# A change to a kernel

A Trainium2 kernel in raw Bass. Each change is traced through the code before it is run; then its result is given, and at the end why.

## The inputs

The reference program's inputs, by name, type and shape:

~~~text
x: float32 [4, 256, 256]
ctx_768: float32 [4, 4096, 192]
mask_BxS2_bf1: bool [4, 4096]
mask_BxS_bf1: bool [4, 256]
L0_xattn_Wq: float32 [256, 256]
L0_xattn_Wk: float32 [192, 256]
L0_xattn_Wv: float32 [192, 256]
L0_xattn_Wo: float32 [256, 256]
L0_attn_Wq: float32 [256, 512]
L0_attn_Wk: float32 [256, 512]
L0_attn_Wv: float32 [256, 512]
L0_attn_Wo: float32 [512, 256]
L0_ffn_gate_W: float32 [8, 256]
L0_ffn_gate_b: float32 [8]
L0_ffn_wi_W: float32 [1024, 256]
L0_ffn_wi_b: float32 [1024]
L0_ffn_wo_W: float32 [256, 1024]
L0_ffn_wo_b: float32 [256]
L0_ffn_lora_A: float32 [8, 4, 256]
L0_ffn_lora_B: float32 [8, 1024, 4]
L1_xattn_Wq: float32 [256, 128]
L1_xattn_Wk: float32 [192, 128]
L1_xattn_Wv: float32 [192, 256]
L1_xattn_W_film_in: float32 [256, 512]
L1_xattn_b_film_in: float32 [512]
L1_xattn_W_film_out: float32 [256, 512]
L1_xattn_b_film_out: float32 [512]
L1_xattn_g_norm_in: float32 [256]
L1_xattn_b_norm_in: float32 [256]
L1_xattn_g_norm_out: float32 [256]
L1_xattn_b_norm_out: float32 [256]
L1_xattn_g_ffn: float32 [256]
L1_xattn_b_ffn: float32 [256]
L1_xattn_W1: float32 [256, 1024]
L1_xattn_b1: float32 [1024]
L1_xattn_W2: float32 [1024, 256]
L1_xattn_b2: float32 [256]
L1_xattn_log_dt: float32 [256]
L1_xattn_A_re: float32 [256, 64]
L1_xattn_A_im: float32 [256, 64]
L1_xattn_C_re: float32 [256, 64]
L1_xattn_C_im: float32 [256, 64]
L1_xattn_D_skip: float32 [256]
L1_xattn_mod_gate: float32 []
L1_attn_Wq: float32 [256, 256]
L1_attn_bq: float32 [256]
L1_attn_Wk: float32 [256, 256]
L1_attn_bk: float32 [256]
L1_attn_Wv: float32 [256, 256]
L1_attn_bv: float32 [256]
L1_attn_Wp: float32 [256, 256]
L1_attn_bp: float32 [256]
L1_ffn_weight: float32 [256, 256]
L1_ffn_bias: float32 [256]
L1_ffn_delta_w: float32 [256, 8]
L1_ffn_delta_act: float32 [1]
~~~

## The kernel

This version passes the check below. Parts that the changes do not touch are left out, as marked.

~~~python
from contextlib import ExitStack, nullcontext
import numpy as np
import concourse.bass as bass
from concourse import mybir
F32 = mybir.dt.float32
BF16 = mybir.dt.bfloat16
I32 = mybir.dt.int32
U8 = mybir.dt.uint8
ALU = mybir.AluOpType
ACT = mybir.ActivationFunctionType
AX = mybir.AxisListType
NB, T, D, NK, CD = 4, 256, 256, 4096, 192
# ... lines 13 to 25 left out
        self.sem, self.step, self.n, self.values, self.counted = sem, step, 0, {}, False
    def up(self, key=None):
        self.n += self.step
        if key is not None:
            assert not self.counted or self.values[key] == self.n, key
            self.values[key] = self.n
        return self.sem, self.step
    def at(self, key):
        return self.sem, self.values[key] if self.counted else 1
    def now(self):
        return self.sem, self.n
    def restart(self):
        self.n, self.counted = 0, True
class Slots:
    def __init__(self, aps):
        self.aps, self.where = aps, {}
        self.restart()
    def restart(self):
        n = len(self.aps)
        self.i, self.until, self.held = -1, [()] * n, [False] * n
    def take(self, key, *until, hold=False):
        n = len(self.aps)
        i = next(k % n for k in range(self.i + 1, self.i + 1 + n) if not self.held[k % n])
        free, self.until[i], self.held[i] = self.until[i], until, hold
        self.i = i
        self.where[key] = i
        return self.aps[i], free
    def release(self, key, *until):
        i = self.where[key]
        self.until[i], self.held[i] = until, False
    def at(self, key):
        return self.aps[self.where[key]]
# ... lines 58 to 66 left out
def woven(lengths, lag=0, depth=2):
    n, r, order = len(lengths), 0, []
    at = [0] * n
    while any(at[k] <= lengths[k] - 1 for k in range(n)):
        for k in range(n):
            ended = at[k] >= lengths[k]
            if ended or r < k * lag or k >= depth and at[k - depth] < lengths[k - depth]:
                continue
            order.append((k, at[k]))
            at[k] += 1
        r += 1
    return order
def mm(e, o, l, r, st, sp):
    return e.matmul(o, l, r, start=st, stop=sp, skip_group_check=True)
def acopy(e, o, i):
    return e.activation(o, i, ACT.Copy)
# ... lines 83 to 85 left out
def build(nc, dr, spec, out):
    ctx = ExitStack()
    with ctx:
        sigs = []
        held = {}
        def sig(name, step=1):
            s = Sig(ctx.enter_context(nc.semaphore(name)), step)
            sigs.append(s)
            return s
# ... lines 95 to 97 left out
        def sbt(c, name, shape, dt=F32):
            names[0] += 1
            return c.enter_context(nc.sbuf_tensor(f"{name}_{names[0]}", shape, dt))
# ... lines 101 to 113 left out
        X = sbt(ctx, "X", [128, 2 * NB, 256])
# ... lines 115 to 118 left out
        R = [ctx.enter_context(nc.psum_tensor(f"R{i}", [128, 1024], F32)) for i in range(3)]
        B2 = [ctx.enter_context(nc.psum_tensor(f"B{i}", [128, 512], F32)) for i in range(2)]
        t_const, cst = pack(ctx, "const")
        ident = cst["ident"]
        LC, LX = dsig("const"), dsig("x")
        FN = {k: sig("stage_end_" + k) for k in ("tensor", "vector", "scalar", "gpsimd")}
        def xrows(b):
            return X[:, 2 * b:2 * b + 2, :]
        def dram_rows(ap):
            return ap.rearrange("(a p) d -> p a d", p=128)
        def tr(e, o, i):
            n = i.shape[0]
            return e.transpose(o, i, ident[0:n, 0:n])
# ... lines 132 to 137 left out
        def norm_stats(e, i, src, S, key):
            for k in range(2):
                e.bn_stats(LNst[:, i, k, :], src[:, k, :]).then_inc(*S.up())
            e.wait_ge(*S.now())
            for k in range(2):
                e.bn_aggr(LNmv[:, i, k, :], LNst[:, i, k, :]).then_inc(*S.up())
            e.wait_ge(*S.now())
            e.tensor_scalar(LNve[:, i, :], LNmv[:, i, :, 1], 1e-5, None, ALU.add).then_inc(*S.up(key))
        def norm_root(e, i):
            return e.tensor_tensor(LNrs[:, i, :], LNve[:, i, :], cst["nhalf"], ALU.pow)
        def norm_apply(e, i, src, dst, S, key):
            for k in range(2):
                ins = e.tensor_scalar(dst[:, k, :], src[:, k, :], LNmv[:, i, k, 0:1], LNrs[:, i, k:k + 1], ALU.subtract, ALU.mult)
            ins.then_inc(*S.up(key))
# ... lines 152 to 157 left out
        def two(ap, a=2):
            return ap.rearrange("p (a t) -> p a t", a=a)
        def row2(v, n=256):
            return v.rearrange("p (o n) -> p o n", o=1).broadcast_to([128, 2, n])
# ... lines 162 to 673 left out
        def stage_hla(c):
# ... lines 675 to 685 left out
            def place(s):
                if s < 6:
                    return ("norm", "xt", "q", "k", "kn", "vn")[s], None
                if s < 26:
                    return "abcde"[(s - 6) % 5], (s - 6) // 5
                return ("f", "out", "add")[s - 26], 3
# ... lines 692 to 796 left out
            def scalar(e):
                for b, s in order:
                    XT, QT, WT, KN, VN, UT, UN, OT = (nb[nm, b % 2] for nm in ("XT", "QT", "WT", "KN", "VN", "UT", "UN", "OT"))
# ... lines 800 to 883 left out
        def stage_moe(c, x1a):
# ... lines 885 to 887 left out
            LG = [sbt(c, f"LG{i}", [128, 2, 40]) for i in range(2)]
            MXX = [sbt(c, f"MXX{i}", [128, 2, 8]) for i in range(2)]
            LM = [sbt(c, f"LM{i}", [128, 2, 32]) for i in range(2)]
# ... lines 891 to 900 left out
            M, V, S, NP, GZ, LW = sig("moe_product"), sig("moe_vector"), sig("moe_inter"), sig("moe_root"), sig("moe_zero"), dsig("w_moe")
# ... lines 902 to 1002 left out
            def scalar(e):
                for kind, *at in plan:
# ... lines 1005 to 1016 left out
                    elif kind == "s4d" and at[0] == "chunk":
                        ch, part = at[1:]
# ... lines 1019 to 1050 left out
            def vector(e):
# ... lines 1052 to 1072 left out
                for kind, *at in plan:
# ... lines 1074 to 1110 left out
                            e.tensor_copy(Z["w1"][0:64, :], Z["dr"][0:64, :]).then_inc(*V4.up())
                            e.tensor_scalar(Z["w1"][64:128, :], Z["di"][64:128, :], -1.0, None, ALU.mult).then_inc(*V4.up())
                            e.tensor_scalar(Z["w2"][0:64, :], Z["di"][0:64, :], -1.0, None, ALU.mult).then_inc(*V4.up())
                            e.tensor_scalar(Z["w2"][64:128, :], Z["dr"][64:128, :], -1.0, None, ALU.mult).then_inc(*V4.up("w2"))
                    elif kind == "s4d" and at[0] == "chunk":
                        ch, part = at[1:]
# ... lines 1117 to 1124 left out
                            e.tensor_tensor(bf["V"], bf["co"], bf["e"], ALU.mult).then_inc(*V4.up(("V", ch)))
# ... lines 1126 to 1141 left out
                    elif kind == "moe":
                        b, s = at
                        i = b % 2
                        xb, lg, mx, lm = xrows(b), LG[i], MXX[i], LM[i]
# ... lines 1146 to 1180 left out
            def gpsimd(e):
# ... lines 1182 to 1184 left out
                for kind, *at in plan:
# ... lines 1186 to 1188 left out
                    elif kind == "s4d" and at[0] == "chunk" and at[2] in (0, 1):
                        ch, part = at[1:]
# ... lines 1191 to 1214 left out
        def stage_x1a(c, x1a):
# ... lines 1216 to 1218 left out
            K1, MRT = OV[:, 0:NK], OV[:, NK:NK + NK // 2].bitcast(BF16)
            SC = [sbt(c, f"SC{i}", [128, 2, NK]) for i in range(2)]
# ... lines 1221 to 1223 left out
            AT = [sbt(c, f"AT{i}", [128, 4, 128]) for i in range(2)]
            QT = [sbt(c, f"QT{i}", [128, 256]) for i in range(2)]
            MV = sbt(c, "MV", [128, 2 * NB, 2])
            RSD = sbt(c, "RSD", [128, 2 * NB])
            XN = sbt(c, "XN", [128, 2, 256])
            XT = two(AT[0][:, :, :].rearrange("p a b -> p (a b)"))
# ... lines 1230 to 1232 left out
            SM = [sbt(c, f"SM{i}", [128, 2, 4]) for i in range(3)]
            ON1, NG1 = sbt(c, "ON1", [128, 1]), sbt(c, "NG1", [128, 1])
            ONB = sbt(c, "ONB", [128, 128], BF16)
            FI = [sbt(c, f"FI{i}", [1, 4], I32) for i in range(2)]
# ... lines 1237 to 1241 left out
            FLAG, NMAX, SUM, REC = range(4)
            NP = 4 * NB
            M, S, V, G = sig("x1_product"), sig("x1_copy"), sig("x1_select"), sig("x1_sum")
# ... lines 1245 to 1248 left out
            def place(p):
                return p // 4, p % 4 // 2, p % 2
# ... lines 1251 to 1264 left out
            def tensor(e):
# ... lines 1266 to 1286 left out
                def scores(p, ch):
                    b, k, hp = place(p)
                    cs = slice(ch * 512, ch * 512 + 512)
                    ps, free = ring.take(("s", p, ch), (S, ("sc", p, ch)))
                    for sg, kk in free:
                        e.wait_ge(*sg.at(kk))
                    if p % 4 == 0:
                        if ch == 0:
                            e.wait_ge(*S.at(("q", b)))
                            e.wait_ge(*MRD.at(b))
                        e.wait_ge(*KC1.at((b, ch)))
                    for n in range(2):
                        r = 32 * (2 * hp + n)
                        mm(e, ps[:, n * 512:n * 512 + 512], ONB[r:r + 1, :], MRT[r:r + 1, cs], True, False)
                    for n in range(2):
                        rows = slice(32 * (2 * hp + n), 32 * (2 * hp + n) + 32)
                        ins = mm(e, ps[:, n * 512:n * 512 + 512], QT[b % 2][rows, 128 * k:128 * k + 128], K1[rows, cs], False, True)
                    ins.then_inc(*M.up(("s", p, ch)))
                def turn(m, g):
                    ps, free = bank.take(("t", m, g), (S, ("t", m, g)))
                    for sg, k in free:
                        e.wait_ge(*sg.at(k))
                    if g == 0:
                        e.wait_ge(*summed(2 * m + 1))
                    for i in range(4):
                        ins = tr(e, ps[:, i * 128:i * 128 + 128], ACC[m % 2][:, (4 * g + i) * 128:(4 * g + i) * 128 + 128])
                    ins.then_inc(*M.up(("t", m, g)))
# ... lines 1314 to 1348 left out
            def scalar(e):
# ... lines 1350 to 1368 left out
                def turned(m, g):
                    if g >= 2 or m > 0:
                        e.wait_ge(*M.at(("c", m, g - 2) if g >= 2 else ("c", m - 1, g + 6)))
                    if (m, g) == (0, 0):
                        e.wait_ge(*M.at(("q", 0)))
                    if g == 4 and query(2 * m + 5) is not None:
                        e.wait_ge(*M.at(("q", query(2 * m + 5))))
                    e.wait_ge(*M.at(("t", m, g)))
                    acopy(e, AT[g % 2][:, :, :], two(bank.at(("t", m, g))[:, :], 4)).then_inc(*S.up(("t", m, g)))
# ... lines 1378 to 1408 left out
            def vector(e):
# ... lines 1410 to 1418 left out
                def mask(b):
# ... lines 1420 to 1435 left out
                    e.tensor_scalar(SM[p % 3][:, h, NMAX:NMAX + 1], t8[:, 0:1], -RS, None, ALU.mult).then_inc(*V.up(("nm", p, h)))
# ... lines 1437 to 1444 left out
                def check(p):
                    sc, t8, fi = SC[p % 2], T8[p % 2], FI[p % 2]
# ... lines 1447 to 1463 left out
                def select(p, h):
                    pm = PM[(2 * p + h) % 3]
                    e.scalar_tensor_tensor(pm[:, :], SC[p % 2][:, h, :], T8[p % 2][:, h, 31:32], pm[:, :], ALU.is_ge, ALU.mult,
                                           accum_out=SM[p % 3][:, h, SUM:SUM + 1]).then_inc(*V.up(("sel", p, h)))
                def add(p, h):
                    sm, acc = SM[p % 3], ACC[place(p)[1]]
                    rc = sm[:, h, REC:REC + 1]
# ... lines 1471 to 1486 left out
                e.tensor_scalar(RSD[:, :], MV[:, :, 1], 1e-5, None, ALU.add).then_inc(*QV.up("ve"))
# ... lines 1488 to 1511 left out
            def gpsimd(e):
# ... lines 1513 to 1515 left out
                for p in range(NP):
                    b, k, hp = place(p)
                    for h in range(2):
# ... lines 1519 to 1521 left out
                        rc = sm[:, h, REC:REC + 1]
# ... lines 1523 to 1572 left out
        def stage_x1b(c, late):
# ... lines 1574 to 1578 left out
            nb = {}
# ... lines 1580 to 1584 left out
            M, V, S, G, LC1 = sig("x1b_product"), sig("x1b_vector"), sig("x1b_copy"), sig("x1b_pool"), dsig("w_x1c")
            order = woven([14] * NB)
# ... lines 1587 to 1698 left out
            def vector(e):
# ... lines 1700 to 1704 left out
                for b, s in order:
                    i = b % 2
                    XN, FI, FO, u, CT2, XF, YF, TA, XQ, HN = (nb[nm, i] for nm in ("XN", "FI", "FO", "u", "CT2", "XF", "YF", "TA", "XQ", "HN"))
                    xb = xrows(b)
# ... lines 1709 to 1717 left out
                    elif s in (2, 3):
                        nm, dst = (("fin", FI), ("fout", FO))[s - 2]
# ... lines 1720 to 1730 left out
                    elif s == 5:
# ... lines 1732 to 1736 left out
                        e.wait_ge(*G.at(("yi", b)))
                        link(YF[:, im, :], YF[:, im, :], XQ, ALU.add, ("yf", b))
                    elif s == 6:
                        e.wait_ge(*M.at(("y", b)))
                        e.wait_ge(*G.at(("sk", b)))
                        e.tensor_tensor(u, two(bank.at(("y", b))[:, :]), CT2, ALU.add).then_inc(*V.up(("y", b)))
                        e.wait_ge(*G.at(("fout", b, 1)))
# ... lines 1744 to 1746 left out
                    elif s == 7:
                        e.wait_ge(*V.at(("xq", b)))
                        norm_stats(e, i, XQ, V, ("ve2", b))
                        e.wait_ge(*G.at(("rs2", b)))
                        norm_apply(e, i, XQ, HN, V, ("hn", b))
                    elif s == 8:
                        e.wait_ge(*V.at(("hn", b)))
                        e.tensor_tensor(HN, HN, row2(w["gf"]), ALU.mult).then_inc(*V.up())
                        link(HN, HN, row2(w["bf"]), ALU.add, ("hb", b))
                    elif s == 12:
                        e.wait_ge(*M.at(("h", b)))
                        e.tensor_tensor(XQ, two(bank.at(("h", b))[:, :]), XQ, ALU.add).then_inc(*V.up(("h", b)))
# ... lines 1759 to 1761 left out
                        e.wait_ge(*G.at(("rs3", b)))
                        norm_apply(e, i, XQ, HN, V, ("ho", b))
                    elif s == 13:
                        e.wait_ge(*V.at(("ho", b)))
                        e.tensor_tensor(HN, HN, row2(w["go"]), ALU.mult).then_inc(*V.up())
                        e.wait_ge(*G.at(("xb", b)))
                        link(xb, xb, HN, ALU.add, ("x", b))
            def gpsimd(e):
                for b, s in order:
                    i = b % 2
                    FI, FO, u, CT2, XF, YF = (nb[nm, i] for nm in ("FI", "FO", "u", "CT2", "XF", "YF"))
                    if s in (0, 1, 7, 12):
                        q = (0, 1, 7, 12).index(s)
                        e.wait_ge(*V.at((f"ve{q}", b)))
                        norm_root(e, i).then_inc(*G.up((f"rs{q}", b)))
                    elif s in (2, 3):
                        nm, dst = (("fin", FI), ("fout", FO))[s - 2]
                        e.wait_ge(*V.at((nm, b)))
                        for h in range(2):
                            part = dst[:, :, 256 * h:256 * h + 256]
                            e.tensor_scalar(part, part, w["mg"], 1.0, ALU.mult, ALU.mult if h else ALU.add).then_inc(*G.up((nm, b, h)))
                    elif s == 5:
                        e.wait_ge(*S.at(("xf", b)))
                        e.tensor_tensor(YF[:, im, :], XF[:, re, :], KF[:, im, :], ALU.mult).then_inc(*G.up(("yi", b)))
                        e.wait_ge(*M.at(("fout", b)))
                        e.tensor_tensor(CT2, u, row2(w["Dsk"]), ALU.mult).then_inc(*G.up(("sk", b)))
                    elif s == 13:
                        e.wait_ge(*V.at(("ho", b)))
                        e.tensor_tensor(xrows(b), xrows(b), row2(w["bo"]), ALU.add).then_inc(*G.up(("xb", b)))
            def sync(e):
                load(e, "x1c", t_x1c, LC1)
                for nm, (t, _) in late.items():
                    load(e, nm, t, LL[nm])
# ... lines 1795 to 1998 stand in the diff
            nb = {}
            for i in range(NB):
                for nm, sh in (("XN", [128, 2, 256]), ("XT", [128, 2, 256]), ("CQ", [128, 2, 256]), ("PW", [128, 2, 256]),
                               ("AM", [128, 2, 8]), ("SCL", [128, 2, 8]), ("RCP", [128, 2, 8]), ("MK", [128, 2, 8])):
                    nb[nm, i] = sbt(c, f"{nm}{i}", sh)
            WT = sbt(c, "WT", [128, 2, 256])
            EDA = sbt(c, "EDA", [128, 1])
            EDW = sbt(c, "EDW", [128, 16])
            M, V, S, NP = sig("q_product"), sig("q_vector"), sig("q_copy"), sig("q_root")
            order = [("w", s) for s in range(1, 5)] + woven([6] * NB, depth=NB)
            def tensor(e):
                for b, s in order:
                    if s == 4:
# ... lines 2012 to 2016 left out
                        transposes(e, ps, nb["CQ", i]).then_inc(*M.up(("xt", b)))
                    elif s == 5:
# ... lines 2019 to 2021 left out
                        e.wait_ge(*S.at(("xt", b)))
# ... lines 2023 to 2026 left out
            def scalar(e):
                e.wait_ge(*LL["qf"].at("qf"))
                for src, dst in (("da", EDA), ("dw", EDW)):
                    e.activation(dst[:, :], w[src], ACT.Tanh, scale=4.0).then_inc(*S.up())
                    e.wait_ge(*S.now())
                    e.activation(dst[:, :], dst[:, :], ACT.Exp, scale=0.5 * LN2).then_inc(*S.up(src))
                for b, s in order:
                    if s == 4:
                        e.wait_ge(*M.at(("xt", b)))
                        dst = WT if b == "w" else nb["XT", b]
                        acopy(e, dst[:, :, :], two(bank.at(("xt", b))[:, :])).then_inc(*S.up(("xt", b)))
            def vector(e):
# ... lines 2039 to 2047 left out
                for b, s in order:
                    i = 0 if b == "w" else b
                    XN, AM, SCL, RCP, MK, CQ, PW = (nb[nm, i] for nm in ("XN", "AM", "SCL", "RCP", "MK", "CQ", "PW"))
# ... lines 2051 to 2056 left out
                    elif s == 1:
                        if b == "w":
                            e.wait_ge(*LL["qf"].at("qf"))
# ... lines 2060 to 2101 left out
                    elif s == 5:
                        xb = xrows(b)
# ... lines 2104 to 2112 left out
                        e.tensor_tensor(xrows(b), xrows(b), row2(w["bias"]), ALU.add).then_inc(*NP.up(("x", b)))
# ... lines 2114 to 2120 left out
        LL = {nm: dsig("w_" + nm) for nm in ("a1", "qf")}
        KM1, KC1, KLD = sig("x1_key_product"), sig("x1_key_copy"), dsig("kernel")
        CT1 = [dsig(f"x1_ct{i}") for i in range(2)]
        OV = sbt(ctx, "OV", [128, 6144])
# ... lines 2125 to 2148 left out
        def vector(e):
            for n, st in enumerate(stages):
                st["vector"](e)
                if n < len(stages) - 1:
                    stage_end(e, "vector", n)
# ... lines 2154 to 2182 left out
def host_layout(I):
    f = np.float32
    z = lambda *s: np.zeros(s, f)
    def rows(wm, parts):
        k, n = wm.shape
        o = z(128, k // parts, n)
        o[:parts] = wm.reshape(k // parts, parts, n).transpose(1, 0, 2)
        return o
    def bcast(v):
        return np.repeat(v.reshape(1, -1), 128, axis=0)
    def padheads(wm):
        k = wm.shape[0]
        o = z(k, 16, 32)
        o[:, :, :16] = wm.reshape(k, 16, 16)
        return o.reshape(k, 512)
    def padrows(wm):
        n = wm.shape[1]
        o = z(16, 32, n)
        o[:, :16] = wm.reshape(16, 16, n)
        return o.reshape(512, n)
# ... lines 2203 to 2205 left out
    DA = np.where(df >= 0, gam ** np.maximum(df, 0), 0.0).astype(f)
    DM = np.where(df >= 1, gam ** np.maximum(df, 0), 0.0).astype(f)
    E17 = z(128, 128)
    for j in range(4):
        E17[32 * j + 16, 32 * j:32 * j + 32] = 1.0
    B16 = np.kron(np.eye(8, dtype=f), np.ones((16, 16), f))
    freq = 2 * np.pi * (g + 0.5) / 512.0
    Fm = np.concatenate([np.cos(np.outer(g, freq)), -np.sin(np.outer(g, freq))], axis=1).astype(f)
    Gm = (np.concatenate([np.cos(np.outer(freq, g)), -np.sin(np.outer(freq, g))], axis=0) * (4.0 / 512.0)).astype(f)
# ... lines 2215 to 2228 stand in the diff
    half = np.concatenate([np.ones((64, 1), f), np.zeros((64, 1), f)])
    packs["s4d"] = dict(ldt=bcast(I["L1_xattn_log_dt"]), Are=dup(I["L1_xattn_A_re"]), Aim=dup(I["L1_xattn_A_im"]),
                        Cre=dup(I["L1_xattn_C_re"]), Cim=dup(I["L1_xattn_C_im"]), q4=half * f(0.25), qpi=half * f(0.5 * np.pi),
                        lv=bcast(np.arange(16, dtype=f)), lu=bcast(16 * np.arange(16, dtype=f)), hpi=np.full((128, 1), 0.5 * np.pi, f))
    packs["x0"] = dict(Wq=rows(I["L0_xattn_Wq"], 128), Wk=rows(I["L0_xattn_Wk"], 96), Wv=rows(I["L0_xattn_Wv"], 96),
                       Wo=rows(padrows(I["L0_xattn_Wo"]), 128), E17=E17, B16=B16)
    packs["hla"] = dict(Wq=rows(I["L0_attn_Wq"], 128), Wk=rows(I["L0_attn_Wk"], 128), Wv=rows(I["L0_attn_Wv"], 128),
                        Wo=rows(I["L0_attn_Wo"], 128), DA=np.concatenate([DA, DA[:, :128]], axis=1),
# ... lines 2237 to 2245 left out
    x1 = {k: I["L1_xattn_" + k] for k in ("Wq", "Wk", "Wv", "W_film_in", "b_film_in", "W_film_out", "b_film_out", "g_norm_in",
                                          "b_norm_in", "g_norm_out", "b_norm_out", "g_ffn", "b_ffn", "W1", "b1", "W2", "b2",
                                          "D_skip", "mod_gate")}
    packs["x1a"] = dict(Wq=rows(x1["Wq"], 128), Wk=rows(x1["Wk"], 96))
    packs["x1b"] = dict(Wv=rows(x1["Wv"], 96), fin=rows(x1["W_film_in"], 128), finb=bcast(x1["b_film_in"]),
                        fout=rows(x1["W_film_out"], 128), foutb=bcast(x1["b_film_out"]), gi=bcast(x1["g_norm_in"]),
                        mg=bcast(x1["mod_gate"].reshape(1)), F=rows(Fm, 128), Gi=rows(Gm, 128))
    packs["x1c"] = dict(bi=bcast(x1["b_norm_in"]), go=bcast(x1["g_norm_out"]), bo=bcast(x1["b_norm_out"]), gf=bcast(x1["g_ffn"]),
# ... lines 2254 to 2266 stand in the diff
    for name, items in packs.items():
        off, views, cols = 0, {}, []
        for k, a in items.items():
            a = np.ascontiguousarray(a, f)
            views[k] = (off, a.shape[1:])
            off += int(np.prod(a.shape[1:]))
            cols.append(a.reshape(128, -1))
        arrays["pk_" + name] = np.ascontiguousarray(np.concatenate(cols, axis=1))
# ... lines 2275 to 2291 left out
~~~

## The check

Each version is built for the chip and then run in the instruction-level simulator with its race detector on. The run must end, and the outputs must be finite and agree with the reference within bounds. A version can fail by a data race, a semaphore race, a deadlock, NaN or inf, wrong values, a read of memory that it has not written, or a refusal by the build. The simulator fills memory that was never written with NaN and refuses most reads of bytes that still belong to an earlier tile.

## Change 1, to the kernel above

~~~diff
--- before.py
+++ after.py
@@ -1795,204 +1795,243 @@
             return dict(tensor=tensor, vector=vector, scalar=scalar, gpsimd=gpsimd, sync=sync, slots=(ring, bank))
         def stage_a1(c, views):
             w = views
-            ring, bank = Slots(R), Slots(B2)
+            SP4 = [R[0][:, 0:512], R[0][:, 512:1024], R[1][:, 0:512], R[1][:, 512:1024]]
+            proj, bank = Slots(R[2:3]), Slots(B2)
             nb = {}
             for i in range(2):
-                for nm, sh in (("XN", [128, 2, 256]), ("XT", [128, 2, 256]), ("Q1", [128, 4, 256]), ("Q2", [128, 4, 256]),
-                               ("KT", [128, 4, 256]), ("VN", [128, 2, 512]), ("PS0", [128, 4, 256]), ("PS1", [128, 4, 256]),
-                               ("PT0", [128, 4, 256]), ("PT1", [128, 4, 256]), ("YT", [128, 4, 256]), ("YS", [128, 256]),
-                               ("RC", [128, 256]), ("MX", [128, 2, 4])):
+                for nm, sh in (("XN", [128, 2, 256]), ("XT", [128, 2, 256]), ("K1", [128, 4, 256]), ("K2", [128, 4, 256]),
+                               ("QT", [128, 4, 256]), ("KT", [128, 4, 256]), ("VN", [128, 2, 272]), ("PS", [128, 4, 384]),
+                               ("PT", [128, 4, 384]), ("YT", [128, 4, 256]), ("MX", [128, 2, 4]), ("SU", [128, 2, 4])):
                     nb[nm, i] = sbt(c, f"{nm}{i}", sh)
-            QMs = [sbt(c, f"QM{i}", [128, 4, 4, 256]) for i in range(2)]
-            M, V, S, NP, GZ = sig("a1_product"), sig("a1_vector"), sig("a1_copy"), sig("a1_root"), sig("a1_zero")
-            order = woven([38] * NB, lag=2)
-            def place(s):
-                if s < 10:
-                    return ("norm", "xt", "q", "qs", "qm", "k", "ks", "kt", "v", "first")[s], 0, 0
-                if s < 34:
-                    return ("mask", "exp", "turn")[s % 3 - 1], (s - 10) // 6, (s - 10) % 6 // 3
-                return ("last", "norm_last", "out", "add")[s - 34], 4, 0
+            IDB, CMB = sbt(c, "IDB", [128, 128], BF16), sbt(c, "CMB", [128, 128], BF16)
+            M, V, S, G = sig("a1_product"), sig("a1_vector"), sig("a1_copy"), sig("a1_pool")
+            NU = 4 * NB
+            parts = (slice(0, 128), slice(128, 384))
+            def pieces(u):
+                if u < 0:
+                    return []
+                b = u // 4 + (2 if u % 4 == 3 else 1)
+                return [(b, p) for p in (("q",), ("k", "v"), ("ks",), ("norm", "xt"))[u % 4]] if b < NB else []
+            begin = [(0, p) for p in ("norm", "xt", "q", "k", "ks", "v")] + [(1, p) for p in ("norm", "xt")]
+            def buf(nm, i):
+                return nb[nm, i % 2]
             def tensor(e):
-                def scores(b, u):
-                    tl, k = u // 2, u % 2
-                    nk = 128 * (k + 1)
-                    ps, free = ring.take(("s", b, u), (V, ("s", b, u)))
-                    for sg, kk in free:
-                        e.wait_ge(*sg.at(kk))
-                    for j in range(4):
-                        ins = mm(e, ps[:, j * 256:j * 256 + nk], QMs[b % 2][:, tl, j, k * 128:k * 128 + 128], nb["KT", b % 2][:, tl, 0:nk], True, True)
-                    ins.then_inc(*M.up(("s", b, u)))
-                def normalise(b, tl):
-                    ps, free = bank.take(("n", b, tl), (V, ("rc", b, tl)))
-                    for sg, kk in free:
-                        e.wait_ge(*sg.at(kk))
-                    e.wait_ge(*S.at(("ys", b, tl)))
-                    mm(e, ps[:, 0:256], w["E17"], nb["YS", b % 2][:, :], True, True).then_inc(*M.up(("n", b, tl)))
-                e.wait_ge(*LL["a1"].at("a1"))
-                for b, s in order:
-                    XN, XT, VN, YT = (nb[nm, b % 2] for nm in ("XN", "XT", "VN", "YT"))
-                    PS, PT = [nb[f"PS{k}", b % 2] for k in range(2)], [nb[f"PT{k}", b % 2] for k in range(2)]
-                    step, tl, k = place(s)
-                    if step == "last" or step == "mask" and k == 0 and tl > 0:
-                        t0 = tl - 1
-                        ps, free = bank.take(("pv", b, t0), (S, ("ys", b, t0)))
-                        for sg, kk in free:
-                            e.wait_ge(*sg.at(kk))
-                        e.wait_ge(*S.at(("pt", b, t0, 1, 1)))
-                        for j in range(4):
-                            cj = slice(128 * t0 + 32 * j, 128 * t0 + 32 * j + 32)
-                            mm(e, ps[32 * j:32 * j + 32, 0:256], VN[:, 0, cj], PT[0][:, j, :], True, False)
-                            ins = mm(e, ps[32 * j:32 * j + 32, 128:256], VN[:, 1, cj], PT[1][:, j, 128:256], False, True)
-                        ins.then_inc(*M.up(("pv", b, t0)))
-                    if step == "xt":
+                def piece(b, p):
+                    XN, XT = buf("XN", b), buf("XT", b)
+                    if p == "xt":
                         ps, free = bank.take(("xt", b), (S, ("xt", b)))
-                        for sg, kk in free:
-                            e.wait_ge(*sg.at(kk))
+                        for sg, k in free:
+                            e.wait_ge(*sg.at(k))
                         e.wait_ge(*V.at(("xn", b)))
                         transposes(e, ps, XN).then_inc(*M.up(("xt", b)))
-                    elif step in ("q", "qs", "k", "ks"):
-                        ps, free = ring.take((step, b), (V, (step, b)))
-                        for sg, kk in free:
-                            e.wait_ge(*sg.at(kk))
-                        if step == "q":
+                    elif p in ("q", "k", "ks"):
+                        ps, free = proj.take((p, b), (V, (p, b)))
+                        for sg, k in free:
+                            e.wait_ge(*sg.at(k))
+                        if p == "q":
                             e.wait_ge(*S.at(("xt", b)))
                         for t4 in range(4):
                             for kc in range(2):
-                                ins = mm(e, ps[:, t4 * 256:t4 * 256 + 256], w["W" + step][:, kc, t4 * 128:t4 * 128 + 128], XT[:, kc, :], kc == 0, kc == 1)
-                        ins.then_inc(*M.up((step, b)))
-                    elif step == "v":
-                        ps, free = ring.take(("v", b), (V, ("v", b)))
-                        for sg, kk in free:
-                            e.wait_ge(*sg.at(kk))
+                                ins = mm(e, ps[:, t4 * 256:t4 * 256 + 256], w["W" + p][:, kc, t4 * 128:t4 * 128 + 128], XT[:, kc, :], kc == 0, kc == 1)
+                        ins.then_inc(*M.up((p, b)))
+                    elif p == "v":
+                        ps, free = bank.take(("v", b), (V, ("v", b)))
+                        for sg, k in free:
+                            e.wait_ge(*sg.at(k))
                         for k2 in range(2):
                             for kc in range(2):
-                                ins = mm(e, ps[:, k2 * 512:k2 * 512 + 512], XT[:, kc, k2 * 128:k2 * 128 + 128], w["Wv"][:, kc, :], kc == 0, kc == 1)
+                                ins = mm(e, ps[:, k2 * 256:k2 * 256 + 256], XT[:, kc, k2 * 128:k2 * 128 + 128], w["Wv"][:, kc, :], kc == 0, kc == 1)
                         ins.then_inc(*M.up(("v", b)))
-                    elif step == "first":
+                def scores(u):
+                    b, tl = u // 4, u % 4
+                    QT, KT = buf("QT", b)[:, tl, :], buf("KT", b)[:, tl, :]
+                    if tl == 0:
+                        e.wait_ge(*V.at(("q", b)))
                         e.wait_ge(*V.at(("kt", b)))
-                        scores(b, 0)
-                    elif step == "exp":
-                        u = tl * 2 + k
-                        if u < 7:
-                            scores(b, u + 1)
-                        if k == 0 and tl > 0:
-                            normalise(b, tl - 1)
-                    elif step == "turn":
-                        for kk in range(k + 1):
-                            ps, free = bank.take(("pt", b, tl, k, kk), (S, ("pt", b, tl, k, kk)))
-                            for sg, k3 in free:
-                                e.wait_ge(*sg.at(k3))
-                            if kk == 0:
-                                e.wait_ge(*S.at(("ex", b, tl, k)))
-                            for j in range(4):
-                                ins = tr(e, ps[:, j * 128:j * 128 + 128], PS[k][:, j, kk * 128:kk * 128 + 128])
-                            ins.then_inc(*M.up(("pt", b, tl, k, kk)))
-                    elif step == "norm_last":
-                        normalise(b, 3)
-                    elif step == "out":
-                        ps, free = bank.take(("out", b), (V, ("out", b)))
-                        for sg, kk in free:
-                            e.wait_ge(*sg.at(kk))
-                        e.wait_ge(*V.at(("y", b, 3)))
-                        for k2 in range(2):
-                            for t4 in range(4):
-                                ins = mm(e, ps[:, k2 * 256:k2 * 256 + 256], YT[:, t4, k2 * 128:k2 * 128 + 128], w["Wp"][:, t4, :], t4 == 0, t4 == 3)
-                        ins.then_inc(*M.up(("out", b)))
+                    if u == 0:
+                        e.wait_ge(*G.at("cm"))
+                    for j in range(4):
+                        rows = slice(32 * j, 32 * j + 32)
+                        if u > 0 and j % 2 == 0:
+                            e.wait_ge(*S.at(("ex", u - 1, j // 2)))
+                        mm(e, SP4[j][:, 0:128], QT[rows, 0:128], KT[rows, 0:128], True, False)
+                    for j in range(4):
+                        rows = slice(32 * j, 32 * j + 32)
+                        mm(e, SP4[j][:, 128:384], QT[rows, 128:256], KT[rows, :], False, False)
+                    for j in range(4):
+                        mm(e, SP4[j][:, 0:128], IDB[:, :], CMB[:, :], False, False)
+                        ins = mm(e, SP4[j][:, 256:384], IDB[:, :], CMB[:, :], False, True)
+                        if j % 2 == 1:
+                            ins.then_inc(*M.up(("s", u, j // 2)))
+                def turn(u):
+                    for n in range(3):
+                        ps, free = bank.take(("pt", u, n), (S, ("pt", u, n)))
+                        for sg, k in free:
+                            e.wait_ge(*sg.at(k))
+                        for j in range(4):
+                            if n < 2 and j == 0:
+                                e.wait_ge(*V.at(("sc", u, n)))
+                            ins = tr(e, ps[:, j * 128:j * 128 + 128], buf("PS", u)[:, j, n * 128:n * 128 + 128])
+                        ins.then_inc(*M.up(("pt", u, n)))
+                def weighted(u):
+                    b, tl = u // 4, u % 4
+                    VN, PT = buf("VN", b), buf("PT", u)
+                    ps, free = bank.take(("pv", u), (S, ("yt", u)))
+                    for sg, k in free:
+                        e.wait_ge(*sg.at(k))
+                    if tl == 0:
+                        e.wait_ge(*V.at(("v", b)))
+                    e.wait_ge(*S.at(("pt", u, 2)))
+                    for j in range(4):
+                        h = 64 * tl + 16 * j
+                        mm(e, ps[32 * j:32 * j + 32, 0:256], VN[:, 0, h:h + 32], PT[:, j, 0:256], True, False)
+                    for j in range(4):
+                        h = 64 * tl + 16 * j
+                        ins = mm(e, ps[32 * j:32 * j + 32, 128:256], VN[:, 1, h:h + 32], PT[:, j, 256:384], False, True)
+                    ins.then_inc(*M.up(("pv", u)))
+                def project(b):
+                    ps, free = bank.take(("out", b), (V, ("out", b)))
+                    for sg, k in free:
+                        e.wait_ge(*sg.at(k))
+                    e.wait_ge(*S.at(("yt", 4 * b + 3)))
+                    for k2 in range(2):
+                        for t4 in range(4):
+                            ins = mm(e, ps[:, k2 * 256:k2 * 256 + 256], buf("YT", b)[:, t4, k2 * 128:k2 * 128 + 128], w["Wp"][:, t4, :], t4 == 0, t4 == 3)
+                    ins.then_inc(*M.up(("out", b)))
+                e.wait_ge(*LL["a1"].at("a1"))
+                for b, p in begin:
+                    piece(b, p)
+                for u in range(NU + 1):
+                    if u < NU:
+                        scores(u)
+                    if u > 0:
+                        turn(u - 1)
+                    for b, p in pieces(u):
+                        piece(b, p)
+                    if u > 0:
+                        weighted(u - 1)
+                    if u >= 5 and u % 4 == 1:
+                        project(u // 4 - 1)
+                project(NB - 1)
             def scalar(e):
-                for b, s in order:
-                    XT, YS = (nb[nm, b % 2] for nm in ("XT", "YS"))
-                    PS, PT = [nb[f"PS{k}", b % 2] for k in range(2)], [nb[f"PT{k}", b % 2] for k in range(2)]
-                    step, tl, k = place(s)
-                    if step == "last" or step == "mask" and k == 0 and tl > 0:
-                        t0 = tl - 1
-                        if t0 > 0:
-                            e.wait_ge(*V.at(("y", b, t0 - 1)))
-                        e.wait_ge(*M.at(("pv", b, t0)))
-                        acopy(e, YS[:, :], bank.at(("pv", b, t0))[:, 0:256]).then_inc(*S.up(("ys", b, t0)))
-                    if step == "xt":
+                def xt(b):
+                    if b >= 2:
+                        e.wait_ge(*M.at(("ks", b - 2)))
+                    e.wait_ge(*M.at(("xt", b)))
+                    acopy(e, buf("XT", b)[:, :, :], two(bank.at(("xt", b))[:, :])).then_inc(*S.up(("xt", b)))
+                def turned(u, n):
+                    if u >= 2 and n == 0:
+                        e.wait_ge(*M.at(("pv", u - 2)))
+                    e.wait_ge(*M.at(("pt", u, n)))
+                    acopy(e, buf("PT", u)[:, :, n * 128:n * 128 + 128], two(bank.at(("pt", u, n))[:, :], 4)).then_inc(*S.up(("pt", u, n)))
+                def exp(u, g):
+                    if u >= 2:
+                        e.wait_ge(*M.at(("pt", u - 2, 2)))
+                        e.wait_ge(*V.at(("sc", u - 2, 1)))
+                    e.wait_ge(*V.at(("mx", u, g)))
+                    for j in (2 * g, 2 * g + 1):
+                        for k in range(2):
+                            ins = e.activation(buf("PS", u)[:, j, parts[k]], SP4[j][:, parts[k]], ACT.Exp, bias=buf("MX", u)[:, k, j:j + 1],
+                                               accum_out=buf("SU", u)[:, k, j:j + 1])
+                    ins.then_inc(*S.up(("ex", u, g)))
+                xt(0)
+                xt(1)
+                for u in range(NU + 1):
+                    if u > 0:
+                        turned(u - 1, 0)
+                        turned(u - 1, 1)
+                    if u < NU:
+                        exp(u, 0)
+                    if u > 0:
+                        turned(u - 1, 2)
+                    if u < NU:
+                        exp(u, 1)
+                    for b, p in pieces(u):
+                        if p == "xt":
+                            xt(b)
+                    if u > 0:
+                        b, tl = (u - 1) // 4, (u - 1) % 4
+                        if tl == 0 and b >= 2:
+                            e.wait_ge(*M.at(("out", b - 2)))
+                        e.wait_ge(*M.at(("pv", u - 1)))
+                        acopy(e, buf("YT", b)[:, tl, :], bank.at(("pv", u - 1))[:, 0:256]).then_inc(*S.up(("yt", u - 1)))
+            def vector(e):
+                def piece(b, p):
+                    xb = xrows(b)
+                    if p == "norm":
+                        norm_stats(e, b % 2, xb, V, ("ve", b))
+                        e.wait_ge(*G.at(("rs", b)))
                         if b >= 2:
-                            e.wait_ge(*V.at(("x", b - 2)))
-                        e.wait_ge(*M.at(("xt", b)))
-                        acopy(e, XT[:, :, :], two(bank.at(("xt", b))[:, :])).then_inc(*S.up(("xt", b)))
-                    elif step == "exp":
-                        nk, u = 128 * (k + 1), tl * 2 + k
-                        e.wait_ge(*V.at(("mx", b, u)))
-                        for j in range(4):
-                            ins = e.activation(PS[k][:, j, 0:nk], PS[k][:, j, 0:nk], ACT.Exp, bias=nb["MX", b % 2][:, k, j:j + 1])
-                        ins.then_inc(*S.up(("ex", b, tl, k)))
-                    elif step == "turn":
-                        for kk in range(k + 1):
-                            e.wait_ge(*M.at(("pt", b, tl, k, kk)))
-                            acopy(e, PT[kk][:, :, k * 128:k * 128 + 128], two(bank.at(("pt", b, tl, k, kk))[:, :], 4)).then_inc(*S.up(("pt", b, tl, k, kk)))
-            def vector(e):
-                def normalise(b, tl):
-                    YS, RC, YT = (nb[nm, b % 2] for nm in ("YS", "RC", "YT"))
-                    e.wait_ge(*M.at(("n", b, tl)))
-                    e.reciprocal(RC[:, :], bank.at(("n", b, tl))[:, 0:256]).then_inc(*V.up(("rc", b, tl)))
-                    e.wait_ge(*V.now())
-                    e.tensor_tensor(YT[:, tl, :], YS[:, :], RC[:, :], ALU.mult).then_inc(*V.up(("y", b, tl)))
+                            e.wait_ge(*M.at(("xt", b - 2)))
+                        norm_apply(e, b % 2, xb, buf("XN", b), V, ("xn", b))
+                    elif p in ("q", "k", "ks"):
+                        dst, rot = buf({"q": "QT", "k": "K1", "ks": "K2"}[p], b), w["rot" + p]
+                        if b >= 2:
+                            if p == "q":
+                                e.wait_ge(*M.at(("s", 4 * (b - 2) + 3, 1)))
+                            else:
+                                e.wait_ge(*V.at(("kt", b - 2)))
+                        e.wait_ge(*M.at((p, b)))
+                        for t4 in range(4):
+                            ins = e.scalar_tensor_tensor(dst[:, t4, :], proj.at((p, b))[:, t4 * 256:t4 * 256 + 256], w["b" + p][:, t4:t4 + 1], rot, ALU.add, ALU.mult)
+                        ins.then_inc(*V.up((p, b)))
+                        if p == "ks":
+                            e.wait_ge(*V.at(("ks", b)))
+                            e.tensor_tensor(buf("KT", b)[:, :, :], buf("K1", b)[:, :, :], buf("K2", b)[:, :, :], ALU.add).then_inc(*V.up(("kt", b)))
+                    elif p == "v":
+                        if b >= 2:
+                            e.wait_ge(*M.at(("pv", 4 * (b - 2) + 3)))
+                        e.wait_ge(*M.at(("v", b)))
+                        e.tensor_tensor(buf("VN", b)[:, :, 0:256], two(bank.at(("v", b))[:, :]), row2(w["bv"]), ALU.add).then_inc(*V.up(("v", b)))
                 e.wait_ge(*LL["a1"].at("a1"))
-                e.wait_ge(*GZ.at("z"))
-                for b, s in order:
-                    XN, Q1, Q2, KT, VN, MX = (nb[nm, b % 2] for nm in ("XN", "Q1", "Q2", "KT", "VN", "MX"))
-                    QM, PS = QMs[b % 2], [nb[f"PS{k}", b % 2] for k in range(2)]
-                    xb = xrows(b)
-                    step, tl, k = place(s)
-                    if step == "norm":
-                        norm_stats(e, b % 2, xb, V, ("ve", b))
-                        e.wait_ge(*NP.at(b))
-                        norm_apply(e, b % 2, xb, XN, V, ("xn", b))
-                    elif step in ("q", "qs", "k", "ks"):
-                        dst, rot = (Q1, Q2)[len(step) - 1], w["rot" + step[0] + "01"[len(step) - 1]]
-                        ps = ring.at((step, b))
-                        if step == "k":
-                            e.wait_ge(*V.at(("qm", b)))
-                        e.wait_ge(*M.at((step, b)))
-                        for t4 in range(4):
-                            ins = e.scalar_tensor_tensor(dst[:, t4, :], ps[:, t4 * 256:t4 * 256 + 256], w["b" + step][:, t4:t4 + 1], rot, ALU.add, ALU.mult)
-                        ins.then_inc(*V.up((step, b)))
-                    elif step == "qm":
-                        e.wait_ge(*V.at(("qs", b)))
-                        for j in range(4):
-                            rows = slice(32 * j, 32 * j + 32)
-                            ins = e.tensor_tensor(QM[rows, :, j, :], Q1[rows, :, :], Q2[rows, :, :], ALU.add)
-                        ins.then_inc(*V.up(("qm", b)))
-                    elif step == "kt":
-                        e.wait_ge(*V.at(("ks", b)))
-                        e.tensor_tensor(KT[:, :, :], Q1[:, :, :], Q2[:, :, :], ALU.add).then_inc(*V.up(("kt", b)))
-                    elif step == "v":
-                        e.wait_ge(*M.at(("v", b)))
-                        e.tensor_tensor(VN[:, :, :], two(ring.at(("v", b))[:, :]), row2(w["bv"], 512), ALU.add).then_inc(*V.up(("v", b)))
-                    elif step == "mask":
-                        nk, u = 128 * (k + 1), tl * 2 + k
-                        so = PS[k][:, :, 0:nk]
-                        cm = w["cm"][:, 128 - 128 * k:128 - 128 * k + nk].rearrange("p (o n) -> p o n", o=1).broadcast_to([128, 4, nk])
-                        if tl > 0:
-                            e.wait_ge(*M.at(("pt", b, tl - 1, k, k)))
-                        e.wait_ge(*M.at(("s", b, u)))
-                        e.tensor_tensor(so, two(ring.at(("s", b, u))[:, :], 4)[:, :, 0:nk], cm, ALU.add).then_inc(*V.up(("s", b, u)))
-                        e.wait_ge(*V.now())
-                        e.tensor_reduce(MX[:, k, :], so, AX.X, ALU.max, negate=True).then_inc(*V.up(("mx", b, u)))
-                    elif step == "exp" and k == 0 and tl > 0:
-                        normalise(b, tl - 1)
-                    elif step == "norm_last":
-                        normalise(b, 3)
-                    elif step == "add":
-                        e.wait_ge(*M.at(("out", b)))
-                        e.tensor_tensor(xb, two(bank.at(("out", b))[:, :]), xb, ALU.add).then_inc(*V.up(("out", b)))
-                        e.wait_ge(*V.now())
-                        e.tensor_tensor(xb, xb, row2(w["bp"]), ALU.add).then_inc(*V.up(("x", b)))
+                for b, p in begin:
+                    piece(b, p)
+                for u in range(NU + 1):
+                    for b, p in pieces(u - 1):
+                        piece(b, p)
+                    if u >= 6 and u % 4 == 2:
+                        added(e, u // 4 - 1)
+                    if u < NU:
+                        if u >= 2:
+                            e.wait_ge(*S.at(("ex", u - 2, 1)))
+                        for g in range(2):
+                            ps = two(R[g][:, :])
+                            e.wait_ge(*M.at(("s", u, g)))
+                            for k in range(2):
+                                ins = e.tensor_reduce(buf("MX", u)[:, k, 2 * g:2 * g + 2], ps[:, :, parts[k]], AX.X, ALU.max, negate=True)
+                            ins.then_inc(*V.up(("mx", u, g)))
+                        e.wait_ge(*S.at(("ex", u, 1)))
+                        e.reciprocal(buf("SU", u)[:, :, :], buf("SU", u)[:, :, :]).then_inc(*V.up(("rc", u)))
+                        e.wait_ge(*V.at(("rc", u)))
+                        for k in range(2):
+                            part = buf("PS", u)[:, :, parts[k]]
+                            by = buf("SU", u)[:, k, :].rearrange("p (n o) -> p n o", o=1).broadcast_to(list(part.shape))
+                            e.tensor_tensor(part, part, by, ALU.mult).then_inc(*V.up(("sc", u, k)))
+                added(e, NB - 1)
+            def added(e, b):
+                xb = xrows(b)
+                e.wait_ge(*M.at(("out", b)))
+                e.tensor_tensor(xb, two(bank.at(("out", b))[:, :]), xb, ALU.add).then_inc(*V.up(("out", b)))
+                e.wait_ge(*V.now())
+                e.tensor_tensor(xb, xb, row2(w["bp"]), ALU.add).then_inc(*V.up(("x", b)))
             def gpsimd(e):
+                def root(b):
+                    e.wait_ge(*V.at(("ve", b)))
+                    norm_root(e, b % 2).then_inc(*G.up(("rs", b)))
                 for i in range(2):
-                    ins = e.memset(QMs[i][:, :, :, :], 0.0)
-                ins.then_inc(*GZ.up("z"))
-                for b, s in order:
-                    if s == 0:
-                        e.wait_ge(*V.at(("ve", b)))
-                        norm_root(e, b % 2).then_inc(*NP.up(b))
+                    e.memset(nb["VN", i][:, :, 256:272], 0.0)
+                e.tensor_copy(IDB[:, :], ident)
+                e.wait_ge(*LL["a1"].at("a1"))
+                e.tensor_copy(CMB[:, :], w["cm"]).then_inc(*G.up("cm"))
+                root(0)
+                root(1)
+                for u in range(NU):
+                    for b, p in pieces(u):
+                        if p == "norm":
+                            root(b)
             def sync(e):
                 pass
-            return dict(tensor=tensor, vector=vector, scalar=scalar, gpsimd=gpsimd, sync=sync, slots=(ring, bank))
+            return dict(tensor=tensor, vector=vector, scalar=scalar, gpsimd=gpsimd, sync=sync, slots=(proj, bank))
         def stage_q(c, views):
             w = views
             ring, bank = Slots(R), Slots(B2)
@@ -2215,14 +2254,10 @@
     inv = (np.float32(1.0) / np.float32(10000.0) ** (np.arange(8, dtype=f) * f(2.0) / f(16.0))).astype(f)
     ang = (np.arange(256, dtype=f)[:, None] * inv[None, :]).astype(f)
     cos, sin = np.cos(ang.astype(np.float64)).T, np.sin(ang.astype(np.float64)).T
-    c32, s32 = z(32, 256), z(32, 256)
-    c32[0:16:2], c32[1:16:2] = cos, cos
-    s32[0:16:2], s32[1:16:2] = -sin, sin
-    rot0, rot1 = np.tile(c32, (4, 1)), np.tile(s32, (4, 1))
+    c16, s16 = np.repeat(cos, 2, axis=0), np.repeat(sin, 2, axis=0)
+    s16[0::2] *= -1.0
     swap = np.arange(256) ^ 1
-    cm = np.where(np.arange(256)[None, :] - 128 <= np.arange(128)[:, None], 0.0, -1e10).astype(f)
-    def hcol(v):
-        return padheads(v.reshape(1, 256)).reshape(4, 128).T
+    cm = np.where(g[None, :128] <= g[:128, None], 0.0, -1e10).astype(f)
     packs = {}
     packs["const"] = dict(ident=np.eye(128, dtype=f), nhalf=np.full((128, 2), -0.5, f))
     dup = lambda a: np.concatenate([a.T, a.T], axis=0)
@@ -2254,13 +2289,18 @@
                         bf=bcast(x1["b_ffn"]), Dsk=bcast(x1["D_skip"]), b2=bcast(x1["b2"]), b1=x1["b1"].reshape(8, 128).T,
                         W1=rows(x1["W1"], 128), W2=rows(x1["W2"], 128))
     a1 = {k: I["L1_attn_" + k] for k in ("Wq", "bq", "Wk", "bk", "Wv", "bv", "Wp", "bp")}
-    bv1 = padheads(a1["bv"].reshape(1, 256))
-    bv1[0, 16::32] = 1.0
-    packs["a1"] = dict(Wq=rows(padheads(a1["Wq"]), 128), Wqs=rows(padheads(a1["Wq"][:, swap]), 128), Wk=rows(padheads(a1["Wk"]), 128),
-                       Wks=rows(padheads(a1["Wk"][:, swap]), 128), Wv=rows(padheads(a1["Wv"]), 128), Wp=rows(padrows(a1["Wp"]), 128),
-                       bq=hcol(a1["bq"]), bqs=hcol(a1["bq"][swap]), bk=hcol(a1["bk"]), bks=hcol(a1["bk"][swap]),
-                       bv=bcast(bv1), E17=E17, bp=bcast(a1["bp"]), rotq0=(rot0 * 0.25).astype(f),
-                       rotq1=(rot1 * 0.25).astype(f), rotk0=rot0, rotk1=rot1, cm=cm)
+    def pairheads(w0, w1):
+        k = w0.shape[0]
+        return np.concatenate([w0.reshape(k, 16, 16), w1.reshape(k, 16, 16)], axis=2).reshape(k, 512)
+    def hcol(v0, v1):
+        return pairheads(v0.reshape(1, 256), v1.reshape(1, 256)).reshape(4, 128).T
+    def rot(t0, t1):
+        return np.tile(np.concatenate([t0, t1]), (4, 1)).astype(f)
+    Wq, Wk, bq, bk = (a1[k] for k in ("Wq", "Wk", "bq", "bk"))
+    packs["a1"] = dict(Wq=rows(pairheads(Wq, Wq[:, swap]), 128), Wk=rows(pairheads(Wk, Wk), 128),
+                       Wks=rows(pairheads(Wk[:, swap], Wk[:, swap]), 128), Wv=rows(a1["Wv"], 128), Wp=rows(padrows(a1["Wp"]), 128),
+                       bq=hcol(bq, bq[swap]), bk=hcol(bk, bk), bks=hcol(bk[swap], bk[swap]), bv=bcast(a1["bv"]),
+                       bp=bcast(a1["bp"]), rotq=rot(0.25 * c16, 0.25 * s16), rotk=rot(c16, c16), rotks=rot(s16, s16), cm=cm)
     packs["qf"] = dict(W=rows(I["L1_ffn_weight"], 128), bias=bcast(I["L1_ffn_bias"]),
                        dw=I["L1_ffn_delta_w"].reshape(2, 128, 8).transpose(1, 0, 2), da=bcast(I["L1_ffn_delta_act"]))
     arrays, spec = {}, {}
~~~

### Trace

1. Hunks in order.
 - stage_a1 slots: `SP4` is the four banks of R[0] and R[1], `proj` is R[2] alone, `bank` is B2.
 - Buffers: QM, Q1, Q2, PS0/1, PT0/1, YS and RC leave. K1, K2, QT, PS/PT [128,4,384], VN 272 wide, SU, IDB and CMB arrive.
 - tensor: mask added by matmul, three transposes per unit, 16-column V heads read 32 wide.
 - scalar: Exp straight from PSUM with `accum_out`. vector: maxima from PSUM, reciprocal, scaling.
 - gpsimd: VN tail memset, IDB, CMB, roots. Semaphores M, V, S, G.
 - host: cm is [128,128]; new rotation tables, `pairheads`, two-argument `hcol`; a1 loses E17 and the padded bv.

2. Names. `"W"+p`, `"b"+p` and `"rot"+p` for q, k, ks give Wq/Wk/Wks, bq/bk/bks and rotq/rotk/rotks, all in the pack. bv is 256 wide, as `row2` expects. `added` sits at the stage's indentation, so it exists before `vector` runs. The `hcol` callers, all in the a1 pack, pass two arguments. SBUF: one set is about 39 KiB against 42 KiB plus 16 KiB of QM before, so space shrinks.

3. Arithmetic. QT rows per head are 16 of (q+bq)·0.25c and 16 of (qs+bqs)·0.25s. KT rows are kc+ks·s in both halves. The 32-row contraction gives (qc+qs·s)·krot/4. `s16[0::2] *= -1.0` matches the old -sin, sin rows. This closes equal.

4. Written bits in `scores`. For j=0, `mm(... [:, 0:128] ..., True, False)` has M=128, so it clears the whole bank in all quadrants. The next writes 128:384 with start False onto clear bits, hence overwrites. IDB.T @ CMB then adds at 0:128 and 256:384, where bits are set. The Trainium skill's PSUM page says exactly this: clear per bank by quadrant, then add where set. Columns 256:384 are keys 128..255 for queries 128..255, the diagonal block; columns 128:256 need no mask. CMB[query,key] has the right orientation, and bf16 -1e10 is finite. Can two row tiles meet in one bank? Row tile j alone writes SP4[j]; the later IDB matmul uses all rows, including group j. The four tiles go to four different banks.

5. PSUM reuse. u=0: `ex(0,0)` is signalled after scalar has waited `mx(0,0)`. u=1: tensor waits `ex(0,0)` before SP4[0], SP4[1], and `ex(0,1)` before SP4[2], SP4[3]. Vector may read R[1] while scalar reads R[0]: different banks. Scalar enters R[1] only after `mx(u,1)`. No shared bank remains.

6. PS, MX, SU. exp(u) waits `pt(u-2,2)` and `sc(u-2,1)`, freeing PS for transposes and both PS and SU for the vector. MX rewriting waits `ex(u-2,1)`. The reciprocal waits `ex(u,1)`, the later scalar signal, so all eight sums exist. Scaling waits `rc`; turn n=0 waits `sc(u,0)`, and n=1 waits `sc(u,1)`, which also covers n=2. All 384 columns of PS are written: 0:128 and 128:384.

7. PT and VN. PT 0:128 holds queries 0-127, 128:256 queries 128-255, both keys 0-127; 256:384 is keys 128-255. `VN[:, 0]` times 0:256 and `VN[:, 1]` times 256:384 into 128:256 is correct. The four starts clear their own quadrants, one per 32j, so the second loop accumulates. h=64·3+16·3=240 reads 240:272; who writes 256:272? The gpsimd memset, ordered before `G.up("cm")`, which tensor waits at u=0. Each Q7 core serves its own partitions in turn, so completion of the last copy implies the earlier memset and IDB copy. Excess rows 16..31 of each head meet the zero rows of `padrows`.

8. Slots, first trips. Takes on `bank`: xt0→0, v0→1, xt1→0; u=1: pt→1,0,1, v1→0, pv0→1; u=2: pt→0,1,0. The first of these waits V v(1), which vector issues at the start of iteration 2, after sc(1), needing scores(1) and ex(1,1), and M k(1) and M v(1) from tensor u=1. Scalar iteration 1 has turned(0,*) available from turn(0). No cycle. `proj`: q0, k0, ks0, each released by the vector; q1 at tensor u=0 waits V ks(0).

9. Does the xt piece at u=3 block? Tensor waits `xn(2)`. Vector reaches norm(2) at iteration 4, after `ex(3,1)`, which needs pt(2,2), issued in turn(2) before the piece. gpsimd at u=3 waits ve(2) and signals rs(2). It closes. At u=5 the slots run v(2)→a, pv(4)→b, out(0)→a; project(0) waits V v(2), issued at vector iteration 6 before `added(0)`. Vector gets there since ex(5,1) rests on scores(5) and on turn(4), both earlier. It closes again.

10. Last trip. u=16 does turn(15), weighted(15), then project(3). u=13 gives project(2); vector has added(0), (1), (2) at 6, 10, 14 and added(3) last. Four batches, each once. pieces(7) brings b=3; pieces(11) is empty. Keys match on every engine.

11. XT reuse: scalar xt(2) waits only `ks(0)`, yet v(0) reads XT after ks(0) in `begin`. Is the read unprotected? The following wait on M xt(2) counts past v(0), and matmuls complete in program order. It is ordered.

12. KT reuse has no direct wait in the ks branch. Earlier on the same vector queue q(2) waited `("s", 3, 1)`, the last unit that reads batch 0's KT. VN(2) waits pv(3), K1 waits kt(0), YT at b=2 waits out(0), XN(2) waits xt(0). LNrs root(2) waits ve(2), which follows norm_apply(0) on the vector queue.

13. Legality. gpsimd touches SBUF only. The tensor_reduce and Exp each have one PSUM operand. The bf16 matmul pair writes fp32 PSUM, and x1a already mixes bf16 ONB with fp32 in one group. The v piece fills 512 fp32 columns, exactly one bank; its two groups run one after the other, so the second clear harms no open sum.

14. Weighing: no step left a fault. The riskiest new access is the score group with bits cleared once and a mask added by matmul, closed by the start flag on the first write in each bank and by the `ex(u-1, j//2)` waits. The forecast is a pass, with residual doubt in the unprinted stage handover.

Verdict before the run: it passes the check (chance of passing: 82 in 100).

### Result

The version passed the check. It also gave the right result on a Trainium2 chip.

## Why change 1 passed

A near version deadlocked:

~~~text
DeadlockException: Deadlock detected!
simulate(): machine quiescent with 10 timeline(s) still parked — deadlock:
  Core 0: PE waits for DVE, DVE waits for PE.
  The program has branches, so an instruction said to be still to come may never run.
  Core 0: PE is stuck at I-12286 (EventSemaphore, just before kernel.py:80): a1_vector (Sem189) is 59 and must be >= 63. DVE I-19414 (TensorTensor, kernel.py:2014) would add 1, but DVE is stuck at it; 72 more instructions would add to it.
[cut]
~~~

From that version to this one:

~~~diff
--- before.py
+++ after.py
@@ -1990,4 +1990,6 @@
                     for b, p in pieces(u - 1):
                         piece(b, p)
+                    if u >= 6 and u % 4 == 2:
+                        added(e, u // 4 - 1)
                     if u < NU:
                         if u >= 2:
@@ -2006,6 +2008,4 @@
                             by = buf("SU", u)[:, k, :].rearrange("p (n o) -> p n o", o=1).broadcast_to(list(part.shape))
                             e.tensor_tensor(part, part, by, ALU.mult).then_inc(*V.up(("sc", u, k)))
-                    if u >= 5 and u % 4 == 1:
-                        added(e, u // 4 - 1)
                 added(e, NB - 1)
             def added(e, b):
~~~

The easiest place to break is the loop over the two `bank` slots and the vector queue. On tensor at u=5 the takes run v(2), pv(4), out(0). With two slots, `project(0)` reuses v(2)'s slot and waits for `V.at(("v", 2))`. Vector issues v(2) from `pieces(5)` at the head of its iteration 6. `added(0)` waits for `M.at(("out", 0))`, so it must come after that piece. The condition `u >= 6 and u % 4 == 2`, placed below the `pieces(u - 1)` loop, ensures this.

The near version called `added` at the end of iteration 5. Recounting a1_vector: 17 from `begin`, 30 from units 0 to 5, 12 from the pieces up to q(2), which makes 59, as the message prints. v(2) would be 63: out(0) 60, x(0) 61, k(2) 62, v(2) 63. This matches "is 59 and must be >= 63". PE stops before a matmul, likely the first of `project(0)`. DVE stops at a TensorTensor that would add 1, likely the first one in `added(0)`. The deciding rule, that each engine runs its stream in order and a slot is taken only after its last reader has signalled, comes from the code and the message.

The trace in hindsight. The forecast was right. Step 9 decided it: "project(0) waits V v(2), issued at vector iteration 6 before `added(0)`" is the exact order that the near version broke. Step 10 places the three in-loop `added` calls correctly at 6, 10 and 14.

One number is wrong. Step 2 says "one set is about 39 KiB"; the buffers add up to 39,104 bytes, which is 38.2 KiB. The conclusion that space shrinks stands.

Step 14 left the unprinted stage handover open. The simulator pass settles it for the checker, and the correct chip result supports the same on trn2.

To carry over. When work moves between iterations of hand-ordered queues that share a two-slot PSUM ring, find for each take the release it waits for. Check that this release is issued on the other engine before that engine waits for the product of the take.
